# A change to a kernel

A Trainium2 kernel in Tile. Each change is traced through the code before it is run; then its result is given, and at the end why.

## The inputs

From the reference program:

~~~python
kernel_name = 'mk_xattn_ffn_d1_seqx_r4_08d96b'
~~~

The reference program's inputs, by name, type and shape:

~~~text
x: float32 [16, 256, 256]
ctx_1024: float32 [16, 256, 256]
L0_xattn_w_q: float32 [256, 256]
L0_xattn_w_k: float32 [256, 256]
L0_xattn_w_v: float32 [256, 256]
L0_xattn_w_o: float32 [256, 256]
L0_ffn_q_node_w: float32 [15, 256]
L0_ffn_q_node_b: float32 [15]
L0_ffn_q_w1: float32 [16, 256, 64]
L0_ffn_q_b1: float32 [16, 64]
L0_ffn_q_w2: float32 [16, 64, 256]
L0_ffn_q_b2: float32 [16, 256]
L0_ffn_k_node_w: float32 [15, 256]
L0_ffn_k_node_b: float32 [15]
L0_ffn_k_w1: float32 [16, 256, 64]
L0_ffn_k_b1: float32 [16, 64]
L0_ffn_k_w2: float32 [16, 64, 256]
L0_ffn_k_b2: float32 [16, 256]
L0_ffn_v_node_w: float32 [15, 256]
L0_ffn_v_node_b: float32 [15]
L0_ffn_v_w1: float32 [16, 256, 64]
L0_ffn_v_b1: float32 [16, 64]
L0_ffn_v_w2: float32 [16, 64, 256]
L0_ffn_v_b2: float32 [16, 256]
~~~

## The kernel

This version passes the check below. Parts that the changes do not touch are left out, as marked.

~~~python
from contextlib import ExitStack
import concourse.bass as bass
import concourse.tile as tile
from concourse import mybir
from concourse.masks import make_identity
from concourse._compat import with_exitstack
FP = mybir.dt.float32
BF = mybir.dt.bfloat16
I32 = mybir.dt.int32
AF = mybir.ActivationFunctionType
ALU = mybir.AluOpType
AX = mybir.AxisListType
P = 128
NB, S, D = 16, 256, 256
T = NB * S
NH, DH = 16, 16
HR = 32
G = P // HR
HCH = NH // G
NF, NL, NN, HW = 3, 16, 15, 64
PB = 2
TP = PB * S
NP = NB // PB
NT = TP // P
DC = D // P
HC = NL * HW // P
NJ = T // P + NL - 1
EPS = 1e-5
MASKED = -1e30
@with_exitstack
def xattn_ffn(ctx: ExitStack, tc: tile.TileContext, x, ctxT, wq, wk, wv, wo,
              node_w, node_b, w1, b1, w2, b2, out):
    nc = tc.nc
    PS = bass.MemoryType.PSUM
    ET = mybir.EngineType
    const = ctx.enter_context(tc.tile_pool(name="const", bufs=1))
    xs = [nc.dram_tensor(f"xs_{f}", (NL * (P + T), D), FP, kind="Internal").ap() for f in range(NF)]
    ys = [nc.dram_tensor(f"ys_{f}", (NJ * P, D), FP, kind="Internal").ap() for f in range(NF)]
    xres = const.tile([P, T // P, D], FP, tag="xres", name="xres")
    ident = const.tile([P, P], FP, tag="ident", name="ident")
    make_identity(nc, ident)
    later = const.tile([P, S], FP, tag="later", name="later")
# ... lines 43 to 45 left out
    own, first = [], []
    for e in range(2):
        for dst, n, row in ((own, DH, DH * e), (first, 1, DH * (1 - e))):
            t = const.tile([P, 1], FP, tag=f"rows{e}{n}", name=f"rows{e}{n}")
            with tc.tile_pool(name="setup", bufs=1) as pool:
                w = pool.tile([P, G, n], FP, tag=f"w{e}{n}", name=f"w{e}{n}")
# ... lines 52 to 57 left out
    for e in range(2):
        t = const.tile([P, 1], FP, tag=f"scaled{e}", name=f"scaled{e}")
        nc.vector.tensor_scalar(t, own[e], DH ** -0.5, None, ALU.mult)
        scaled.append(t)
    above = const.tile([P, P], BF, tag="above", name="above")
# ... lines 63 to 65 left out
    every = const.tile([P, P], BF, tag="every", name="every")
    nc.gpsimd.memset(every, 1.0)
    region = const.tile([P, NF, NL], FP, tag="region", name="region")
    nc.gpsimd.iota(region, pattern=[[0, NF], [P + T, NL]], base=P, channel_multiplier=0,
                   allow_small_or_imprecise_dtypes=True)
    number = const.tile([P, 1], FP, tag="number", name="number")
    nc.gpsimd.iota(number, pattern=[[0, 1]], base=0, channel_multiplier=1,
                   allow_small_or_imprecise_dtypes=True)
    leaves = const.tile([P, T // P, NF, NL], BF, tag="leaves", name="leaves")
    dest = const.tile([P, T // P, NF], FP, tag="dest", name="dest")
    dest_i = const.tile([P, T // P, NF], I32, tag="dest_i", name="dest_i")
    ones = const.tile([P, NT * NF, 1], FP, tag="ones", name="ones")
    nc.gpsimd.memset(ones, 1.0)
    parts = const.tile([P, 2 * NT], FP, tag="parts", name="parts")
    nc.gpsimd.memset(parts, -1.0 / D)
    eps = const.tile([P, 2 * NT], FP, tag="eps", name="eps")
    nc.gpsimd.memset(eps, EPS)
    tot = const.tile([P, NF * NL], FP, tag="tot", name="tot")
    follows = const.tile([P, NF, NL], FP, tag="follows", name="follows")
    nc.gpsimd.memset(follows, 1.0)
    nc.gpsimd.memset(follows[:, :, 0:1], 0.0)
    nb_sb = const.tile([P, 1], FP, tag="nb", name="nb_sb")
    nc.gpsimd.memset(nb_sb, 0.0)
    for e in range(2):
        nc.gpsimd.dma_start(out=nb_sb[HW * e:HW * e + NF * NN, :], in_=node_b.rearrange("o n -> n o"))
    leafw = ctx.enter_context(tc.tile_pool(name="leafw", bufs=2))
    AFTER = {"reuse_waits": "tile"}
    b1_sb = const.tile([HW, NF, NL // 2, 2], FP, tag="b1", name="b1_sb")
    for e in range(2):
        nc.gpsimd.dma_start(out=b1_sb[:, :, :, e],
                            in_=b1[e * HW:(e + 1) * HW, :].rearrange("h (f c) -> h f c", f=NF))
    w1_sb, w2_sb = {}, {}
    def leaf_weights(f, pool, engine):
        w1_sb[f] = pool.tile([P, DC, NL * HW], FP, tag="w1", name=f"w1_{f}")
        engine.dma_start(out=w1_sb[f], in_=w1[f].rearrange("(c p) n -> p c n", p=P))
        w2_sb[f] = pool.tile([HW + 1, NL, D], FP, tag="w2", name=f"w2_{f}")
        engine.dma_start(out=w2_sb[f][0:HW], in_=w2[f].rearrange("(l h) n -> h l n", h=HW))
        engine.dma_start(out=w2_sb[f][HW:HW + 1], in_=b2[f:f + 1])
    nc.scalar.preload_act_table_set("natural_log_exp_and_others")
    late = ctx.enter_context(tc.tile_pool(name="late", bufs=2))
    def first_stage(stack):
        one = stack.enter_context(tc.tile_pool(name="one", bufs=1))
        two = stack.enter_context(tc.tile_pool(name="two", bufs=2))
        three = stack.enter_context(tc.tile_pool(name="three", bufs=3))
        six = stack.enter_context(tc.tile_pool(name="six", bufs=6))
        ps = stack.enter_context(tc.tile_pool(name="ps_c", bufs=1, space=PS))
        banks = [[ps.tile([P, TP], FP, tag=f"b{i}{g}", name=f"bank{i}{g}") for g in range(G)] for i in range(2)]
        xts, cts = {}, {}
        def load_x(p):
            xts[p] = xres[:, p * NT:(p + 1) * NT, :]
            nc.sync.dma_start(out=xts[p], in_=x[p * TP:(p + 1) * TP, :].rearrange("(t p) d -> p t d", p=P))
        def load_ctx(p):
            cts[p] = two.tile([P, DC, TP], FP, tag="ctx", name=f"ctx_{p}")
            nc.sync.dma_start(out=cts[p], in_=ctxT[:, p * TP:(p + 1) * TP].rearrange("(c p) t -> p c t", p=P))
        load_x(0)
        load_ctx(0)
        def weight(name, src):
            t = one.tile([P, DC, src.shape[1]], FP, tag=name, name=name)
            nc.sync.dma_start(out=t, in_=src.rearrange("(c p) n -> p c n", p=P))
            return t
        wk_sb, wq_sb, wv_sb, wo_sb = (weight(n, w) for n, w in (("wk", wk), ("wq", wq), ("wv", wv), ("wo", wo)))
        nw_sb = one.tile([P, DC, HW], FP, tag="nw", name="nw")
# ... lines 128 to 130 left out
        for i in range(2):
            va = one.tile([P, NT, NH, HR], FP, tag=f"va{i}", name=f"va{i}")
# ... lines 133 to 135 left out
            mx = one.tile([P, 2, G, HR], FP, tag=f"mx{i}", name=f"mx{i}")
            nc.gpsimd.memset(mx, 0.0)
            mxs.append(mx)
        spots, used = [banks[0] + banks[1]], [0]
        def bank():
            used[0] += 1
            return spots[0][(used[0] - 1) % len(spots[0])]
        qTs, kTs, aTs, xns, xnTs, gos, ways, sofar = {}, {}, {}, {}, {}, {}, {}, {}
        sums = one.tile([P, 2 * NT], FP, tag="sums", name="sums")
        negm = one.tile([P, 2 * NT], FP, tag="negm", name="negm")
        squares = one.tile([P, 2 * NT], FP, tag="squares", name="squares")
        def add_up(p, tiles):
            for t in tiles:
                junk = two.tile([P, D], BF, tag="junka", name=f"junks_{p}_{t}")
                nc.scalar.activation(junk, xts[p][:, t, :], AF.Identity, accum_out=sums[:, t:t + 1])
        def means(a, b):
            nc.vector.tensor_tensor(negm[:, a:b], sums[:, a:b], parts[:, a:b], ALU.mult)
        def spread(k, p, tiles):
            for t in tiles:
                junk = two.tile([P, D], BF, tag="junka", name=f"junkq_{k}_{p}_{t}")
                nc.scalar.activation(junk, xts[p][:, t, :], AF.Square, bias=negm[:, 4 * k + t:4 * k + t + 1],
                                     accum_out=squares[:, 4 * k + t:4 * k + t + 1])
        scales, logs = {}, {}
        def roots(a, b, name):
            n = b - a
            ve = three.tile([P, 2 * NT], FP, tag="ve", name=f"ve{name}")[:, 0:n]
            nc.vector.scalar_tensor_tensor(ve, squares[:, a:b], 1.0 / D, eps[:, a:b], ALU.mult, ALU.add)
            ln = three.tile([P, 2 * NT], FP, tag="ln", name=f"ln{name}")[:, 0:n]
            nc.scalar.activation(ln, ve, AF.Ln)
            y = three.tile([P, 2 * NT], FP, tag="y0", name=f"y0{name}")[:, 0:n]
            nc.scalar.activation(y, ln, AF.Exp, scale=-0.5)
            logs[0] = ve, y
        def rstd(a, b, name):
            ve, y = logs[0]
            t = three.tile([P, 2 * NT], FP, tag="yt", name=f"yt{name}")[:, 0:b - a]
            nc.vector.tensor_tensor(t, ve, y, ALU.mult)
            nc.vector.scalar_tensor_tensor(t, t, -0.5, y, ALU.mult, ALU.mult)
            rs = two.tile([P, 2 * NT], FP, tag="rs", name=f"rs{name}")
            nc.vector.scalar_tensor_tensor(rs[:, a:b], t, 1.5, y, ALU.add, ALU.mult)
            nm = two.tile([P, 2 * NT], FP, tag="nm", name=f"nm{name}")
            nc.vector.tensor_tensor(nm[:, a:b], negm[:, a:b], rs[:, a:b], ALU.mult)
            scales[0] = rs, nm
        def normalise(k, p, tiles):
            kind = "ab"[k]
            if tiles[0] == 0:
                pool = late if k else one
                xns[kind, p] = pool.tile([P, NT, D], FP, tag="xn" + kind, name=f"xn{kind}{p}")
            rs, nm = scales[0]
            for t in tiles:
                i = 4 * k + t
                nc.gpsimd.tensor_scalar(xns[kind, p][:, t, :], xts[p][:, t, :], rs[:, i:i + 1], nm[:, i:i + 1],
                                        ALU.mult, ALU.add)
        def turn(kind, p, h):
            if h == 0:
                xnTs[kind, p] = one.tile([P, DC, TP], FP, tag="xnT" + kind, name=f"xnT{kind}_{p}")
            pt = bank().rearrange("p (c t) -> p c t", c=DC)
            for c in range(DC):
                for t in range(2):
                    nc.tensor.transpose(pt[:, c, t * P:(t + 1) * P], xns[kind, p][:, 2 * h + t, c * P:(c + 1) * P], ident)
            nc.scalar.copy(xnTs[kind, p][:, :, h * S:(h + 1) * S], pt)
        def project(p, m, w, src, dst, scale, bias):
            pk = bank()
            for d in range(DC):
                nc.tensor.matmul(pk, w[:, d, m * P:(m + 1) * P], src[:, d, :], start=(d == 0), stop=(d == DC - 1))
            for e in range(2):
                nc.scalar.activation(dst[:, 2 * m + e, :], pk, AF.Identity, scale=scale[e], bias=bias[e])
        def queries(p, m):
            if m == 0:
                qTs[p] = two.tile([P, HCH, TP], FP, tag="xqT", name=f"xqT_{p}")
            project(p, m, wq_sb, xnTs["a", p], qTs[p], scaled, (0.0, 0.0))
        def keys(p, m):
            if m == 0:
                kTs[p] = two.tile([P, HCH, TP], FP, tag="xkT", name=f"xkT_{p}")
                aTs[p] = two.tile([P, DC, TP], FP, tag="aT", name=f"aT_{p}")
            project(p, m, wk_sb, cts[p], kTs[p], own, first)
        def values(p, h):
            pv = bank()
            for t in range(2):
                for d in range(DC):
                    at = (2 * h + t) * P
                    nc.tensor.matmul(pv[:, t * D:(t + 1) * D], cts[p][:, d, at:at + P], wv_sb[:, d, :],
                                     start=(d == 0), stop=(d == DC - 1))
            nc.scalar.copy(vas[p % 2][:, 2 * h:2 * h + 2, :, 0:DH], pv.rearrange("p (t h d) -> p t h d", t=2, d=DH))
        def residual(p, h):
            po = bank()
            for t in range(2):
                for d in range(DC):
                    at = (2 * h + t) * P
                    nc.tensor.matmul(po[:, t * D:(t + 1) * D], aTs[p][:, d, at:at + P], wo_sb[:, d, :],
                                     start=(d == 0), stop=(d == DC - 1))
            for t in range(2):
                xt = xts[p][:, 2 * h + t, :]
                nc.vector.tensor_tensor_reduce(xt, po[:, t * D:(t + 1) * D], xt, 1.0, 0.0, ALU.add, ALU.add,
                                               sums[:, NT + 2 * h + t:NT + 2 * h + t + 1])
        turned_nodes, backs = {}, {}
        def nodes(p, a=0, n=NT):
            w = n // 2 * P
            pn = bank()[:, 0:w]
            for d in range(DC):
                for e in range(2):
                    at = a * P + e * w
                    nc.tensor.matmul(pn[HW * e:HW * e + HW], nw_sb[:, d, :], xnTs["b", p][:, d, at:at + w],
                                     start=(d == 0), stop=(d == DC - 1), skip_group_check=True)
            tn = one.tile([P, D], FP, tag="tn", name=f"tn_{p}_{a}")
            nc.scalar.activation(tn[:, 0:w], pn, AF.Identity, bias=nb_sb)
            turned_nodes[p, a] = tn
        def back(p, a=0, n=NT):
            tn = turned_nodes.pop((p, a))
            pt = bank()[:, 0:n * HW].rearrange("p (j r) -> p j r", r=P)
            for j in range(n // 2):
                nc.tensor.transpose(pt[:, j, :], tn[:, j * P:(j + 1) * P], ident)
            gos[p, a] = two.tile([P, NT, NF * NN], FP, tag="go", name=f"go_{p}_{a}")[:, 0:n]
            for e in range(2):
                nc.vector.tensor_scalar(gos[p, a][:, e * n // 2:(e + 1) * n // 2], pt[:, :, HW * e:HW * e + NF * NN], 0.0, None, ALU.is_ge)
        def route(p, levels, a=0, n=NT):
            t0 = p * NT + a
            go = gos[p, a].rearrange("p t (f n) -> p (t f) n", f=NF)
            for k in levels:
                if k == 8:
                    nxt = leaves[:, t0:t0 + n].rearrange("p t f (k e) -> p (t f) k e", e=2)
                else:
                    nxt = two.tile([P, NT * NF, k, 2], FP, tag=f"w{2 * k}", name=f"way{2 * k}_{p}_{a}")[:, 0:n * NF]
                way = ways.pop((p, a)) if k > 1 else ones[:, 0:n * NF]
                nc.vector.tensor_tensor(nxt[:, :, :, 1], way, go[:, :, k - 1:2 * k - 1], ALU.mult)
                nc.vector.tensor_tensor(nxt[:, :, :, 0], way, nxt[:, :, :, 1], ALU.subtract)
                ways[p, a] = nxt.rearrange("p t n e -> p t (n e)")
        def add_leaves(p, a=0, n=NT):
            t0 = p * NT + a
            for t in range(t0, t0 + n + (t0 + n == T // P - 2)):
                sofar[t] = six.tile([P, NF * NL], BF, tag="sofar", name=f"sofar_{t}")
                if t == 0:
                    nc.gpsimd.memset(sofar[t], 0.0)
                else:
                    nc.gpsimd.tensor_tensor(sofar[t], sofar[t - 1],
                                            leaves[:, t - 1].rearrange("p f l -> p (f l)"), ALU.add)
        rows = []
        ranks = {}
        def tile_leaves(t):
            return leaves[:, t].rearrange("p f l -> p (f l)")
        def totals():
            t = T // P - 2
            bank_of_totals = bank()
            for i, b in enumerate((sofar[t], tile_leaves(t), tile_leaves(t + 1))):
                nc.tensor.matmul(bank_of_totals[:, 0:NF * NL], every, b, start=(i == 0), stop=(i == 2))
            nc.vector.tensor_copy(tot, bank_of_totals[:, 0:NF * NL])
        def counts(p, a=0, n=NT):
# ... lines 282 to 289 left out
            rk = two.tile([P, NT, NF * NL], FP, tag="rk", name=f"rk_{t0}")[:, 0:n]
# ... lines 291 to 295 left out
        def places(p, a=0, n=NT):
            t0 = p * NT + a
            nc.vector.tensor_reduce(dest[:, t0:t0 + n].rearrange("p t f -> p (t f)"), ranks.pop((p, a)), AX.X, ALU.add)
            nc.vector.tensor_tensor(dest_i[:, t0:t0 + n], dest[:, t0:t0 + n], dest[:, t0:t0 + n], ALU.max)
            rows.extend((f, t0 + t, xns["b", p][:, a + t, :]) for f in range(NF) for t in range(n))
            rows.sort(key=lambda r: r[0] if r[1] >= (NP - 2) * NT else -1)
        scatters, ending = {f: [] for f in range(NF)}, [False]
        zero = one.tile([P, D], FP, tag="tn", name="zero")
        nc.gpsimd.memset(zero, 0.0)
        def zeros():
            for f in range(NF):
                z = nc.gpsimd.dma_start(out=xs[f].rearrange("(l r) d -> r l d", l=NL)[0:P],
                                        in_=zero.unsqueeze(1).to_broadcast([P, NL, D]))
                tc.add_to_no_dep_group(f"xs_{f}", z.ins)
                scatters[f].append(z)
        def send(n):
            if ending[0]:
                n = min(n, sum(f == 0 or t < (NP - 2) * NT for f, t, _ in rows))
            for f, t, row in rows[:n]:
                s = nc.gpsimd.indirect_dma_start(
                    out=xs[f], out_offset=bass.IndirectOffsetOnAxis(ap=dest_i[:, t, f:f + 1], axis=0),
                    in_=row, in_offset=None)
                if scatters[f]:
                    tc.declare_no_dep(s.ins, group=f"xs_{f}", reason="each token has a row of its own")
                tc.add_to_no_dep_group(f"xs_{f}", s.ins)
                scatters[f].append(s)
            del rows[:n]
        at2, probabilities = {}, {}
        def maxima(bk, p, b, c):
# ... lines 325 to 331 left out
            for g in range(G):
                for qt in range(2):
                    n = (qt + 1) * P
                    junk = two.tile([P, S], BF, tag="junk", name=f"junk_{p}_{b}_{c}_{qt}_{g}")
                    nc.vector.tensor_tensor_reduce(junk[:, 0:n], bk[g][:, qt * P:qt * P + n], later[:, S - n:], -1.0,
                                                   -MASKED, ALU.add, ALU.min, mxs[c % 2][:, qt, g, h:h + 1])
        def turn_max(bk, p, b, c):
            pm = bk[2][:, 0:S]
            for qt in range(2):
                nc.tensor.transpose(pm[:, qt * P:(qt + 1) * P], mxs[c % 2][:, qt].rearrange("p h r -> p (h r)"), ident)
            q = qTs[p][:, c, b * S:(b + 1) * S]
            nc.vector.tensor_tensor(q, pm, q, ALU.add)
        def probs(bk, p, b, c):
            q, k = qTs[p][:, c, b * S:(b + 1) * S], kTs[p][:, c, b * S:(b + 1) * S]
            for kt in range(2):
                for g in range(G):
                    r = slice(HR * g, HR * g + HR)
                    nc.tensor.matmul(bk[g][:, 0:3 * P].rearrange("p (k n) -> p k n", n=P)[:, kt:3 - kt:2 - kt, :],
                                     k[r, kt * P:(kt + 1) * P], q[r, kt * P:], start=True, stop=True)
            pT = two.tile([P, G, 3, P], FP, tag="pT", name=f"pT_{p}_{b}_{c}")
            pf = pT.rearrange("p g k n -> p g (k n)")
            for g in range(G):
                nc.scalar.activation(pf[:, g, :], bk[g][:, 0:3 * P], AF.Exp)
            probabilities[p, b, c] = pT
        def causal(p, b, c):
            pf = probabilities[p, b, c].rearrange("p g k n -> p g (k n)")
            nc.gpsimd.affine_select(out=pf[:, :, 0:S], in_=pf[:, :, 0:S], compare_op=ALU.is_ge, fill=0.0, base=0,
                                    pattern=[[0, G], [0, 2], [1, P]], channel_multiplier=-1)
        def weighted(bk, p, b, c):
# ... lines 361 to 368 left out
            tv = two.tile([P, S // HR, HR], FP, tag="tv", name=f"tv_{p}_{b}_{c}")
            nc.vector.transpose(tv.rearrange("p n r -> p (n r)"), av)
            rd = three.tile([P, S // HR], FP, tag="rd", name=f"rd_{p}_{b}_{c}")
            nc.vector.reciprocal(rd, tv[:, :, DH])
            m, e = divmod(c, 2)
            if e == 0:
                at2[b, m] = two.tile([P, S // HR, 2, DH], FP, tag="at2", name=f"at2_{p}_{b}_{m}")
# ... lines 376 to 378 left out
        def turned_back(p, b, c):
            m, e = divmod(c, 2)
            if e == 1:
                nc.vector.transpose(aTs[p][:, m, b * S:(b + 1) * S], at2[b, m].rearrange("p n e d -> p (n e d)"))
        STEPS = PB * HCH
# ... lines 384 to 387 left out
            def put(i, where, f, *args):
                plan[i][where].append(lambda: f(*args))
            def norm(i, k, q, tiles, name):
                a, b = 4 * k + tiles[0], 4 * k + tiles[-1] + 1
                put(i, 2, means, a, b)
                put(i, 2, spread, k, q, tiles)
                put(i, 2, roots, a, b, name)
                put(i, 2, rstd, a, b, name)
                put(i, 2, normalise, k, q, tiles)
# ... lines 397 to 498 left out
        LATER = {2: lambda: leaf_weights(0, leafw, nc.gpsimd), 12: lambda: leaf_weights(1, leafw, nc.gpsimd), 6: zeros}
# ... lines 500 to 544 left out
        def finish():
            send(len(rows))
            ending[0] = False
            return scatters, lambda: send(1), [xns["b", p] for p in range(NP - 2, NP)]
        return finish
    def tables(pool, psum):
        shape = [P, NF, NL]
        flat = lambda t: t.rearrange("p f l -> p (f l)")
        cnt = pool.tile(shape, I32, tag="cnt", name="cnt")
        nc.vector.tensor_scalar(flat(cnt), tot, float(P - 1), None, ALU.add)
        nc.vector.tensor_scalar(cnt, cnt, 7, None, ALU.logical_shift_right)
        end = pool.tile(shape, FP, tag="end", name="end")
        nc.vector.tensor_tensor_scan(flat(end), flat(follows), flat(cnt), 0.0, ALU.mult, ALU.add)
        past = pool.tile([P, NF, NL + 1], FP, tag="past", name="past")
        nc.vector.memset(past[:, :, 0:1], 1.0)
        nc.vector.tensor_scalar(past[:, :, 1:], end, number, None, ALU.is_le)
        shift = pool.tile(shape, FP, tag="shift", name="shift")
        nc.vector.scalar_tensor_tensor(flat(shift), flat(end), float(P), tot, ALU.mult, ALU.subtract)
        nc.vector.tensor_tensor(shift, shift, region, ALU.subtract)
        begin = pool.tile(shape, FP, tag="begin", name="begin")
        nc.vector.scalar_tensor_tensor(begin, number.to_broadcast([P, NF * NL]).rearrange("p (f l) -> p f l", l=NL),
                                       float(P), shift, ALU.mult, ALU.subtract)
        mine = pool.tile(shape, FP, tag="mine", name="mine")
        nc.vector.tensor_tensor(mine, past[:, :, 0:NL], past[:, :, 1:], ALU.subtract)
        tab = pool.tile([P, 2, NF], FP, tag="tab", name="tab")
        nc.vector.tensor_reduce(tab[:, 0, :], past[:, :, 1:NL], AX.X, ALU.add)
        rows = []
        for f in range(NF):
            own = pool.tile([P, NL], FP, tag=f"own{f}", name=f"own{f}")
            nc.vector.tensor_tensor_reduce(own, begin[:, f, :], mine[:, f, :], 1.0, 0.0, ALU.mult, ALU.add,
                                           tab[:, 1, f:f + 1])
            pr = psum.tile([1, 2, P // 2], FP, tag="h", name=f"prow_{f}")
            for i in range(2):
                nc.tensor.matmul(pr[:, i, :], tab[:, i, f:f + 1], ident[:, 0:P // 2], start=True, stop=True)
            row = pool.tile([1, 2, P // 2], I32, tag=f"row{f}", name=f"row{f}")
            nc.vector.tensor_copy(row, pr)
            rows.append(row)
        return rows, shift
    def second_stage(stack, scatters, send_one, rest):
        one = stack.enter_context(tc.tile_pool(name="f_one", bufs=1, **AFTER))
        three = stack.enter_context(tc.tile_pool(name="f_three", bufs=3, **AFTER))
        six = stack.enter_context(tc.tile_pool(name="f_six", bufs=6, **AFTER))
        ten = stack.enter_context(tc.tile_pool(name="f_ten", bufs=10, **AFTER))
        ps = stack.enter_context(tc.tile_pool(name="ps_f", bufs=2, space=PS, **AFTER))
        leaf_weights(2, one, nc.sync)
        NBUF = 4
        ws1_all = one.tile([P, NBUF, DC, P], FP, tag="ws1", name="ws1")
        hT_all = one.tile([HW + 1, NBUF, P], FP, tag="hT", name="hT")
        nc.gpsimd.memset(ws1_all[:, :, :, HW:], 0.0)
        nc.gpsimd.memset(hT_all[HW:], 1.0)
        ws1 = [ws1_all[:, i] for i in range(NBUF)]
        hT = [hT_all[:, i] for i in range(NBUF)]
        row, shift = tables(one, ps)
        spot_i = const.tile([P, NF, T // P], I32, tag="spot_i", name="spot_i")
        spot_of.append(spot_i)
        def spots(f):
            own = one.tile([P, T // P, NL], FP, tag="own", name=f"own_{f}")
            nc.vector.tensor_tensor(own, leaves[:, :, f, :],
                                    shift[:, f, :].unsqueeze(1).to_broadcast([P, T // P, NL]), ALU.mult)
            spot = one.tile([P, T // P], FP, tag="spot", name=f"spot_{f}")
            nc.vector.tensor_reduce(spot, own, AX.X, ALU.add)
            nc.vector.tensor_tensor(spot_i[:, f, :], spot, dest[:, :, f], ALU.add)
        why = "worked out on chip from counts, and clamped"
        work = [(f, j) for f in range(NF) for j in range(NJ)]
        xTs, ys_ps = {}, {}
        def fetch(i):
            f, j = work[i]
            at = nc.values_load(row[f][0:1, 1, j:j + 1], engines=[ET.SP], min_val=0, max_val=NL * (P + T) - P,
                                skip_runtime_bounds_check_because=why)
            xt = ten.tile([P, D], FP, tag="xt", name=f"xt_{f}_{j}")
            ld = nc.sync.dma_start(out=xt, in_=xs[f][bass.ds(at, P), :])
            for s in scatters[f]:
                tc.add_manual_dep(ld.ins, s.ins.name, mybir.DependencyInfo(
                    mybir.DependencyClass.Sync, mybir.DependencyReason.DATA), reason="any token may be read")
            return xt
        leaf_of = {}
        tick = one.tile([1, 1], FP, tag="tick", name="tick")
        def leaf(i, engine):
            f, j = work[i]
            return nc.values_load(row[f][0:1, 0, j:j + 1], engines=[engine], min_val=0, max_val=NL - 1,
                                  skip_runtime_bounds_check_because=why)
        def staged(i):
            f, j = work[i]
            w = w1_sb[f].rearrange("p c (l h) -> p c l h", h=HW)
            nc.vector.tensor_copy(ws1[i % NBUF][:, :, 0:HW],
                                  w[:, :, bass.ds(leaf(i, ET.DVE), 1), :].rearrange("p c l h -> p c (l h)"))
            leaf_of[i] = leaf(i, ET.PE)
        def turn(i, xt):
            if i % 2 == 0:
                xTs[i // 2] = ps.tile([P, 2, DC, P], FP, tag="x", name=f"px_{i}")
            pt = xTs[i // 2]
            for c in range(DC):
                nc.tensor.transpose(pt[:, i % 2, c, :], xt[:, c * P:(c + 1) * P], ident)
            if i % 2 or i == len(work) - 1:
                n = i % 2 + 1
                xT = three.tile([P, 2, DC, P], FP, tag="xT", name=f"xT_{i}")
                nc.scalar.copy(xT[:, 0:n], pt[:, 0:n])
                xTs[i // 2] = xT
        def layer1(i):
            ph = ps.tile([P, P], FP, tag="h", name=f"ph_{i}")
            w = ws1[i % NBUF]
            for c in range(DC):
                nc.tensor.matmul(ph, w[:, c, :], xTs[i // 2][:, i % 2, c, :], start=(c == 0), stop=(c == DC - 1))
            f, j = work[i]
            nc.scalar.activation(hT[i % NBUF][0:HW], ph[0:HW], AF.Relu,
                                 bias=b1_sb[:, f].rearrange("h c e -> h (c e)")[:, bass.ds(leaf(i, ET.Activation), 1)])
        def layer2(i):
            f, j = work[i]
            if j % 2 == 0:
                ys_ps[f, j // 2] = ps.tile([P, 2, D], FP, tag="y", name=f"py_{f}_{j}")
            py = ys_ps[f, j // 2]
            nc.tensor.matmul(py[:, j % 2, :], hT[i % NBUF],
                             w2_sb[f][:, bass.ds(leaf_of.pop(i), 1), :].rearrange("h l d -> h (l d)"),
                             start=True, stop=True)
            if j % 2 or j == NJ - 1:
                n = j % 2 + 1
                y = six.tile([P, 2, D], FP, tag="y", name=f"y_{f}_{j}")
                nc.vector.tensor_copy(y[:, 0:n], py[:, 0:n])
                j0 = j - j % 2
                nc.sync.dma_start(out=ys[f][j0 * P:(j + 1) * P, :].rearrange("(t p) d -> p t d", p=P), in_=y[:, 0:n])
        AHEAD = 9
        fetched = {i: fetch(i) for i in range(AHEAD)}
        for i in range(len(work) + 4):
            if i + AHEAD < len(work):
                fetched[i + AHEAD] = fetch(i + AHEAD)
            if i in (NJ, NJ + 4, NJ + 8):
                spots((i - NJ) // 4)
            if i < len(work):
                staged(i)
                turn(i, fetched.pop(i))
            if 0 <= i - 2 < len(work):
                layer1(i - 2)
            if 0 <= i - 3 < len(work):
                layer2(i - 3)
            f, j = divmod(i, NJ)
            if f == 0 and i % 2 == 0 and 4 <= i < 40 or 0 < f < NF and j >= 7 and j % 5:
                nc.gpsimd.tensor_copy(tick, hT[(i - 2) % NBUF][0:1, 0:1])
                if f == 0:
                    send_one()
                else:
                    next(rest, None)
        assert next(rest, rest) is rest
    def gathers(pool, sent):
        for f in range(2):
            old = [w1_sb[f].rearrange("p c (t d) -> p (c t) d", d=D)] + (sent if f else [])
            old = [t[:, i] for t in old for i in range(t.shape[1])]
            room = 2 * NB - len(old)
            for t in range(2 * NB):
                got[f, t] = gather(pool.tile([P, D], FP, tag=f"g{f}", bufs=room, name=f"g_{f}_{t}") if t < room
                                   else old[t - room], f, t)
                yield
    def gather(g, f, t):
        nc.gpsimd.indirect_dma_start(
            out=g, out_offset=None, in_=ys[f],
            in_offset=bass.IndirectOffsetOnAxis(ap=spot_of[0][:, f, t:t + 1], axis=0))
        return g
    def third_stage(stack, pool):
        two = stack.enter_context(tc.tile_pool(name="a_two", bufs=2, **AFTER))
        three = stack.enter_context(tc.tile_pool(name="a_three", bufs=3, **AFTER))
        ps = stack.enter_context(tc.tile_pool(name="ps_a", bufs=2, space=PS, **AFTER))
        def v(t):
            if t < n:
                got[2, t] = gather(pool.tile([P, D], FP, tag="g2", bufs=6, name=f"g_2_{t}"), 2, t)
        def turn(b, f):
            pt = ps.tile([P, DC, S], FP, tag="t", name=f"pt_{f}_{b}")
            for i in range(2):
                g = got.pop((f, 2 * b + i))
                for c in range(DC):
                    nc.tensor.transpose(pt[:, c, i * P:(i + 1) * P], g[:, c * P:(c + 1) * P], ident)
            tT = two.tile([P, DC, S], FP, tag=f"T{f}", name=f"T_{f}_{b}")
            (nc.scalar.copy if f else nc.vector.tensor_copy)(tT, pt)
            return tT
        def probs(b, qt, qT, kT):
            pz = ps.tile([P, S], FP, tag="z", name=f"pz_{b}_{qt}")
            for d in range(DC):
                nc.tensor.matmul(pz, qT[:, d, qt * P:(qt + 1) * P], kT[:, d, :],
                                 start=(d == 0), stop=(d == DC - 1))
            mx = three.tile([P, 1], FP, tag="fmx", name=f"fmx_{b}_{qt}")
            nc.vector.tensor_reduce(mx, pz, AX.X, ALU.max)
            nc.vector.tensor_scalar(mx, mx, -D ** -0.5, None, ALU.mult)
            pr = three.tile([P, S], FP, tag="pr", name=f"pr_{b}_{qt}")
            den = three.tile([P, 1], FP, tag="den", name=f"den_{b}_{qt}")
            nc.scalar.activation(pr, pz, AF.Exp, bias=mx, scale=D ** -0.5, accum_out=den)
            rd = three.tile([P, 1], FP, tag="frd", name=f"frd_{b}_{qt}")
            nc.vector.reciprocal(rd, den)
            return pr, rd
        def turned(b, qt, pr):
            pt = ps.tile([P, 2, P], FP, tag="u", name=f"ptf_{b}_{qt}")
            for kt in range(2):
                nc.tensor.transpose(pt[:, kt, :], pr[:, kt * P:(kt + 1) * P], ident)
            pT = two.tile([P, 2, P], FP, tag="fpT", name=f"fpT_{b}_{qt}")
            nc.scalar.copy(pT, pt)
            return pT
        def result(b, qt, pT, rd, v):
            t = 2 * b + qt
            po = ps.tile([P, D], FP, tag="o", name=f"po3_{t}")
            for kt in range(2):
                nc.tensor.matmul(po, pT[:, kt, :], v[kt], start=(kt == 0), stop=(kt == 1))
            ot = three.tile([P, D], FP, tag="ot", name=f"ot_{t}")
            nc.vector.scalar_tensor_tensor(ot, po, rd, xres[:, t, :], ALU.mult, ALU.add)
            nc.sync.dma_start(out=out[t * P:(t + 1) * P, :], in_=ot)
# ... lines 746 to 749 left out
        for i in range(n + 2):
            b, qt = divmod(i, 2)
            v(i + 2)
            if i < n:
                made[i] = probs(b, qt, *turns[b])
                if b + 1 < NB:
                    turns.setdefault(b + 1, []).append(turn(b + 1, qt))
            if 0 < i <= n:
                pTs[i - 1] = turned(*divmod(i - 1, 2), made[i - 1][0])
# ... lines 759 to 765 left out
        with tc.manual_schedule(engines={ET.PE, ET.DVE, ET.Activation, ET.Pool}):
            finish = first_stage(stack)
        scatters, send_one, sent = finish()
    pool = ctx.enter_context(tc.tile_pool(name="gather", bufs=2, **AFTER))
    rest = gathers(pool, sent)
    with ExitStack() as stack:
        with tc.manual_schedule(engines={ET.PE, ET.DVE, ET.Pool}):
            second_stage(stack, scatters, send_one, rest)
    with tc.manual_schedule(engines={ET.PE, ET.Pool}):
        third_stage(ctx, pool)
def kernel(**inputs):
    import numpy as np
    import concourse.bacc as bacc
    from concourse.bass_utils import run_bass_kernel_spmd
    def laid(a):
        return np.ascontiguousarray(np.asarray(a))
    f = [{n: np.asarray(inputs[f"L0_ffn_{k}_{n}"]) for n in
          ("node_w", "node_b", "w1", "b1", "w2", "b2")} for k in "qkv"]
    arrays = {
        "x": laid(np.asarray(inputs["x"]).reshape(T, D)),
        "ctxT": laid(np.asarray(inputs["ctx_1024"]).reshape(T, D).T),
        "wq": laid(np.asarray(inputs["L0_xattn_w_q"]).T),
        "wk": laid(np.asarray(inputs["L0_xattn_w_k"]).T),
        "wv": laid(np.asarray(inputs["L0_xattn_w_v"]).T),
        "wo": laid(np.asarray(inputs["L0_xattn_w_o"]).T),
        "node_w": laid(np.concatenate([w["node_w"] for w in f]).T),
        "node_b": laid(np.concatenate([w["node_b"] for w in f])[None]),
        "w1": laid(np.stack([w["w1"].transpose(1, 0, 2).reshape(D, NL * HW) for w in f])),
        "b1": laid(np.stack([w["b1"].reshape(HC, P) for w in f]).reshape(NF * HC, P).T),
        "w2": laid(np.stack([w["w2"].reshape(NL * HW, D) for w in f])),
        "b2": laid(np.stack([w["b2"] for w in f])),
    }
    nc = bacc.Bacc("TRN2", target_bir_lowering=False, num_devices=1)
    args = [nc.dram_tensor(f"in_{n}", a.shape, mybir.dt.from_np(a.dtype), kind="ExternalInput").ap()
            for n, a in arrays.items()]
    args.append(nc.dram_tensor("out", (T, D), FP, kind="ExternalOutput").ap())
    with tile.TileContext(nc) as tc:
        xattn_ffn(tc, *args)
    r = run_bass_kernel_spmd(nc, [{f"in_{n}": a for n, a in arrays.items()}], core_ids=[0])
    return np.asarray(r.results[0]["out"]).reshape(NB, S, D)
~~~

## The check

Each version is built for the chip and then run in the instruction-level simulator with its race detector on. The run must end, and the outputs must be finite and agree with the reference within bounds. A version can fail by a data race, a semaphore race, a deadlock, NaN or inf, wrong values, a read of memory that it has not written, or a refusal by the build. The simulator fills memory that was never written with NaN and refuses most reads of bytes that still belong to an earlier tile. Tile gives a tile its slot at its first write; tiles of one tag take their slots in the order in which the code first writes them, while other ready work may be reordered; a deadlock over slots is found when the kernel is built.

## Change 1, to the kernel above

~~~diff
--- before.py
+++ after.py
@@ -24,7 +24,8 @@
 NT = TP // P
 DC = D // P
 HC = NL * HW // P
-NJ = T // P + NL - 1
+NJ = T // P + NL // 2
+NJ1 = NJ - NL // 2
 EPS = 1e-5
 MASKED = -1e30
 @with_exitstack
@@ -68,8 +69,14 @@
     region = const.tile([P, NF, NL], FP, tag="region", name="region")
     nc.gpsimd.iota(region, pattern=[[0, NF], [P + T, NL]], base=P, channel_multiplier=0,
                    allow_small_or_imprecise_dtypes=True)
-    number = const.tile([P, 1], FP, tag="number", name="number")
-    nc.gpsimd.iota(number, pattern=[[0, 1]], base=0, channel_multiplier=1,
+    number = []
+    for e, (base, by) in enumerate(((0, 1), (2 * NJ - 1, -1))):
+        t = const.tile([P, 1], FP, tag=f"number{e}", name=f"number{e}")
+        nc.gpsimd.iota(t, pattern=[[0, 1]], base=base, channel_multiplier=by,
+                       allow_small_or_imprecise_dtypes=True)
+        number.append(t)
+    name_of = const.tile([P, 2, NL], FP, tag="name_of", name="name_of")
+    nc.gpsimd.iota(name_of, pattern=[[0, 2], [1, NL]], base=0, channel_multiplier=0,
                    allow_small_or_imprecise_dtypes=True)
     leaves = const.tile([P, T // P, NF, NL], BF, tag="leaves", name="leaves")
     dest = const.tile([P, T // P, NF], FP, tag="dest", name="dest")
@@ -81,19 +88,22 @@
     eps = const.tile([P, 2 * NT], FP, tag="eps", name="eps")
     nc.gpsimd.memset(eps, EPS)
     tot = const.tile([P, NF * NL], FP, tag="tot", name="tot")
-    follows = const.tile([P, NF, NL], FP, tag="follows", name="follows")
+    follows = const.tile([P, NF, 2, NL], FP, tag="follows", name="follows")
     nc.gpsimd.memset(follows, 1.0)
-    nc.gpsimd.memset(follows[:, :, 0:1], 0.0)
+    nc.gpsimd.memset(follows[:, :, :, 0:1], 0.0)
+    past = const.tile([P, NF, 2, NL + 1], FP, tag="past", name="past")
+    nc.gpsimd.memset(past[:, :, :, 0:1], 1.0)
     nb_sb = const.tile([P, 1], FP, tag="nb", name="nb_sb")
     nc.gpsimd.memset(nb_sb, 0.0)
     for e in range(2):
         nc.gpsimd.dma_start(out=nb_sb[HW * e:HW * e + NF * NN, :], in_=node_b.rearrange("o n -> n o"))
     leafw = ctx.enter_context(tc.tile_pool(name="leafw", bufs=2))
     AFTER = {"reuse_waits": "tile"}
-    b1_sb = const.tile([HW, NF, NL // 2, 2], FP, tag="b1", name="b1_sb")
-    for e in range(2):
-        nc.gpsimd.dma_start(out=b1_sb[:, :, :, e],
-                            in_=b1[e * HW:(e + 1) * HW, :].rearrange("h (f c) -> h f c", f=NF))
+    b1_sb = const.tile([P, NF, NL // 2, 2], FP, tag="b1", name="b1_sb")
+    for h in range(2):
+        for e in range(2):
+            nc.gpsimd.dma_start(out=b1_sb[h * HW:(h + 1) * HW, :, :, e],
+                                in_=b1[e * HW:(e + 1) * HW, :].rearrange("h (f c) -> h f c", f=NF))
     w1_sb, w2_sb = {}, {}
     def leaf_weights(f, pool, engine):
         w1_sb[f] = pool.tile([P, DC, NL * HW], FP, tag="w1", name=f"w1_{f}")
@@ -548,45 +558,59 @@
             return scatters, lambda: send(1), [xns["b", p] for p in range(NP - 2, NP)]
         return finish
     def tables(pool, psum):
-        shape = [P, NF, NL]
-        flat = lambda t: t.rearrange("p f l -> p (f l)")
-        cnt = pool.tile(shape, I32, tag="cnt", name="cnt")
-        nc.vector.tensor_scalar(flat(cnt), tot, float(P - 1), None, ALU.add)
-        nc.vector.tensor_scalar(cnt, cnt, 7, None, ALU.logical_shift_right)
+        shape = [P, NF, 2, NL]
+        flat = lambda t: t.rearrange("p f k l -> p (f k l)")
+        per = lambda t: t.rearrange("p (f l) -> p f l", f=NF)
+        H = P // 2
+        up = pool.tile(shape, I32, tag="up", name="up")
+        for k in range(2):
+            nc.vector.tensor_scalar(up[:, :, k, :], per(tot), float((k + 1) * H - 1), None, ALU.add)
+        nc.vector.tensor_scalar(up, up, 7, None, ALU.logical_shift_right)
+        cnt = pool.tile(shape, FP, tag="cnt", name="cnt")
+        nc.vector.tensor_scalar(cnt[:, :, 0, :], up[:, :, 0, :], 2.0, None, ALU.mult)
+        nc.vector.tensor_tensor(cnt[:, :, 1, :], up[:, :, 1, :], up[:, :, 0, :], ALU.subtract)
         end = pool.tile(shape, FP, tag="end", name="end")
         nc.vector.tensor_tensor_scan(flat(end), flat(follows), flat(cnt), 0.0, ALU.mult, ALU.add)
-        past = pool.tile([P, NF, NL + 1], FP, tag="past", name="past")
-        nc.vector.memset(past[:, :, 0:1], 1.0)
-        nc.vector.tensor_scalar(past[:, :, 1:], end, number, None, ALU.is_le)
-        shift = pool.tile(shape, FP, tag="shift", name="shift")
-        nc.vector.scalar_tensor_tensor(flat(shift), flat(end), float(P), tot, ALU.mult, ALU.subtract)
-        nc.vector.tensor_tensor(shift, shift, region, ALU.subtract)
+        begun = pool.tile(shape, FP, tag="begun", name="begun")
+        nc.vector.tensor_tensor(begun, end, cnt, ALU.subtract)
+        base = pool.tile([P, NF, NL], FP, tag="base", name="base")
+        nc.vector.tensor_tensor(base, cnt[:, :, 0, :], cnt[:, :, 1, :], ALU.add)
+        nc.vector.scalar_tensor_tensor(base, base, -float(H), region, ALU.mult, ALU.add)
+        nc.vector.tensor_tensor(base, base, per(tot), ALU.add)
+        for k in range(2):
+            nc.vector.tensor_scalar(past[:, :, k, 1:], end[:, :, k, :], number[k], None, ALU.is_le)
+        mine = end
+        nc.vector.tensor_tensor(mine, past[:, :, :, 0:NL], past[:, :, :, 1:], ALU.subtract)
+        shift = pool.tile([P, NF, NL], FP, tag="shift", name="shift")
+        nc.vector.scalar_tensor_tensor(shift, begun[:, :, 0, :], float(H), base, ALU.mult, ALU.subtract)
         begin = pool.tile(shape, FP, tag="begin", name="begin")
-        nc.vector.scalar_tensor_tensor(begin, number.to_broadcast([P, NF * NL]).rearrange("p (f l) -> p f l", l=NL),
-                                       float(P), shift, ALU.mult, ALU.subtract)
-        mine = pool.tile(shape, FP, tag="mine", name="mine")
-        nc.vector.tensor_tensor(mine, past[:, :, 0:NL], past[:, :, 1:], ALU.subtract)
+        nc.vector.scalar_tensor_tensor(begin[:, :, 0, :], number[0].to_broadcast([P, NF * NL])
+                                       .rearrange("p (f l) -> p f l", f=NF), float(H), shift, ALU.mult, ALU.subtract)
+        nc.vector.scalar_tensor_tensor(begin[:, :, 1, :], cnt[:, :, 0, :], float(H), base, ALU.mult, ALU.add)
         tab = pool.tile([P, 2, NF], FP, tag="tab", name="tab")
-        nc.vector.tensor_reduce(tab[:, 0, :], past[:, :, 1:NL], AX.X, ALU.add)
         rows = []
         for f in range(NF):
-            own = pool.tile([P, NL], FP, tag=f"own{f}", name=f"own{f}")
-            nc.vector.tensor_tensor_reduce(own, begin[:, f, :], mine[:, f, :], 1.0, 0.0, ALU.mult, ALU.add,
-                                           tab[:, 1, f:f + 1])
-            pr = psum.tile([1, 2, P // 2], FP, tag="h", name=f"prow_{f}")
+            own = pool.tile([P, 2, 2, NL], FP, tag="own_tab", name=f"own_tab{f}")
+            for i, of in enumerate((name_of, begin[:, f])):
+                nc.vector.tensor_tensor_reduce(own[:, i], of, mine[:, f], 1.0, 0.0, ALU.mult, ALU.add,
+                                               tab[:, i, f:f + 1])
+            pr = psum.tile([1, 2, 2 * NJ], FP, tag="r", bufs=1, name=f"prow_{f}")
             for i in range(2):
-                nc.tensor.matmul(pr[:, i, :], tab[:, i, f:f + 1], ident[:, 0:P // 2], start=True, stop=True)
-            row = pool.tile([1, 2, P // 2], I32, tag=f"row{f}", name=f"row{f}")
+                nc.tensor.matmul(pr[:, i, :], tab[:, i, f:f + 1], ident[:, 0:2 * NJ], start=True, stop=True)
+            row = pool.tile([1, 2, 2 * NJ], I32, tag=f"row{f}", name=f"row{f}")
             nc.vector.tensor_copy(row, pr)
             rows.append(row)
-        return rows, shift
+        more = pool.tile([P, NF, NL], FP, tag="more", name="more")
+        nc.vector.tensor_scalar(more, begun[:, :, 1, :], -float(H), float(H * (2 * NJ - 1)), ALU.mult, ALU.add)
+        nc.vector.tensor_tensor(more, more, begin[:, :, 1, :], ALU.subtract)
+        nc.vector.tensor_tensor(more, more, shift, ALU.subtract)
+        return rows, shift, begin[:, :, 1, :], more
     def second_stage(stack, scatters, send_one, rest):
         one = stack.enter_context(tc.tile_pool(name="f_one", bufs=1, **AFTER))
         three = stack.enter_context(tc.tile_pool(name="f_three", bufs=3, **AFTER))
         six = stack.enter_context(tc.tile_pool(name="f_six", bufs=6, **AFTER))
         ten = stack.enter_context(tc.tile_pool(name="f_ten", bufs=10, **AFTER))
         ps = stack.enter_context(tc.tile_pool(name="ps_f", bufs=2, space=PS, **AFTER))
-        leaf_weights(2, one, nc.sync)
         NBUF = 4
         ws1_all = one.tile([P, NBUF, DC, P], FP, tag="ws1", name="ws1")
         hT_all = one.tile([HW + 1, NBUF, P], FP, tag="hT", name="hT")
@@ -594,41 +618,55 @@
         nc.gpsimd.memset(hT_all[HW:], 1.0)
         ws1 = [ws1_all[:, i] for i in range(NBUF)]
         hT = [hT_all[:, i] for i in range(NBUF)]
-        row, shift = tables(one, ps)
+        row, shift, limit, more = tables(one, ps)
         spot_i = const.tile([P, NF, T // P], I32, tag="spot_i", name="spot_i")
         spot_of.append(spot_i)
         def spots(f):
-            own = one.tile([P, T // P, NL], FP, tag="own", name=f"own_{f}")
-            nc.vector.tensor_tensor(own, leaves[:, :, f, :],
-                                    shift[:, f, :].unsqueeze(1).to_broadcast([P, T // P, NL]), ALU.mult)
+            wide = [P, T // P, NL]
+            of = lambda t: t[:, f, :].unsqueeze(1).to_broadcast(wide)
+            own = one.tile(wide, FP, tag="own", name=f"own_{f}")
             spot = one.tile([P, T // P], FP, tag="spot", name=f"spot_{f}")
-            nc.vector.tensor_reduce(spot, own, AX.X, ALU.add)
-            nc.vector.tensor_tensor(spot_i[:, f, :], spot, dest[:, :, f], ALU.add)
+            yield nc.vector.tensor_tensor(own, dest[:, :, f].unsqueeze(2).to_broadcast(wide), of(limit), ALU.is_ge)
+            yield nc.vector.tensor_tensor(own, own, of(more), ALU.mult)
+            yield nc.vector.tensor_tensor(own, own, of(shift), ALU.add)
+            yield nc.vector.tensor_tensor(own, own, leaves[:, :, f, :], ALU.mult)
+            yield nc.vector.tensor_reduce(spot, own, AX.X, ALU.add)
+            yield nc.vector.tensor_tensor(spot_i[:, f, :], spot, dest[:, :, f], ALU.add)
         why = "worked out on chip from counts, and clamped"
-        work = [(f, j) for f in range(NF) for j in range(NJ)]
+        order = [j for k in range(NJ - NJ1) for j in (4 * k, 4 * k + 1, 4 * k + 2, 4 * k + 3, NJ1 + k)]
+        work = [(f, j) for f in range(NF) for j in order]
         xTs, ys_ps = {}, {}
+        def halves(j):
+            return range(2 if j >= NJ1 else 1)
         def fetch(i):
             f, j = work[i]
-            at = nc.values_load(row[f][0:1, 1, j:j + 1], engines=[ET.SP], min_val=0, max_val=NL * (P + T) - P,
-                                skip_runtime_bounds_check_because=why)
             xt = ten.tile([P, D], FP, tag="xt", name=f"xt_{f}_{j}")
-            ld = nc.sync.dma_start(out=xt, in_=xs[f][bass.ds(at, P), :])
-            for s in scatters[f]:
-                tc.add_manual_dep(ld.ins, s.ins.name, mybir.DependencyInfo(
-                    mybir.DependencyClass.Sync, mybir.DependencyReason.DATA), reason="any token may be read")
+            n = P // len(halves(j))
+            for e in halves(j):
+                at = nc.values_load(row[f][0:1, 1, 2 * j + e:2 * j + e + 1], engines=[ET.SP], min_val=0,
+                                    max_val=NL * (P + T) - P, skip_runtime_bounds_check_because=why)
+                ld = nc.sync.dma_start(out=xt[e * n:(e + 1) * n], in_=xs[f][bass.ds(at, n), :])
+                for s in scatters[f]:
+                    tc.add_manual_dep(ld.ins, s.ins.name, mybir.DependencyInfo(
+                        mybir.DependencyClass.Sync, mybir.DependencyReason.DATA), reason="any token may be read")
             return xt
-        leaf_of = {}
+        leaf_of, second = {}, {}
         tick = one.tile([1, 1], FP, tag="tick", name="tick")
-        def leaf(i, engine):
+        def leaf(i, e, engine):
             f, j = work[i]
-            return nc.values_load(row[f][0:1, 0, j:j + 1], engines=[engine], min_val=0, max_val=NL - 1,
+            return nc.values_load(row[f][0:1, 0, 2 * j + e:2 * j + e + 1], engines=[engine], min_val=0, max_val=NL - 1,
                                   skip_runtime_bounds_check_because=why)
         def staged(i):
             f, j = work[i]
             w = w1_sb[f].rearrange("p c (l h) -> p c l h", h=HW)
-            nc.vector.tensor_copy(ws1[i % NBUF][:, :, 0:HW],
-                                  w[:, :, bass.ds(leaf(i, ET.DVE), 1), :].rearrange("p c l h -> p c (l h)"))
-            leaf_of[i] = leaf(i, ET.PE)
+            for e in halves(j):
+                l = leaf(i, e, ET.DVE)
+                nc.vector.tensor_copy(ws1[i % NBUF][:, :, e * HW:(e + 1) * HW],
+                                      w[:, :, bass.ds(l, 1), :].rearrange("p c l h -> p c (l h)"))
+            leaf_of[i] = leaf(i, 0, ET.PE)
+            if j >= NJ1:
+                second[i] = one.tile([HW + 1, D], FP, tag="second", name=f"second_{i}")
+                nc.vector.tensor_copy(second[i], w2_sb[f][:, bass.ds(l, 1), :].rearrange("h l d -> h (l d)"))
         def turn(i, xt):
             if i % 2 == 0:
                 xTs[i // 2] = ps.tile([P, 2, DC, P], FP, tag="x", name=f"px_{i}")
@@ -646,29 +684,41 @@
             for c in range(DC):
                 nc.tensor.matmul(ph, w[:, c, :], xTs[i // 2][:, i % 2, c, :], start=(c == 0), stop=(c == DC - 1))
             f, j = work[i]
-            nc.scalar.activation(hT[i % NBUF][0:HW], ph[0:HW], AF.Relu,
-                                 bias=b1_sb[:, f].rearrange("h c e -> h (c e)")[:, bass.ds(leaf(i, ET.Activation), 1)])
+            n = P // len(halves(j))
+            b = b1_sb[:, f].rearrange("h c e -> h (c e)")
+            for e in halves(j):
+                r = slice(e * HW, (e + 1) * HW)
+                nc.scalar.activation(hT[i % NBUF][0:HW, e * n:(e + 1) * n], ph[r, e * n:(e + 1) * n], AF.Relu,
+                                     bias=b[r, bass.ds(leaf(i, e, ET.Activation), 1)])
         def layer2(i):
             f, j = work[i]
-            if j % 2 == 0:
-                ys_ps[f, j // 2] = ps.tile([P, 2, D], FP, tag="y", name=f"py_{f}_{j}")
-            py = ys_ps[f, j // 2]
-            nc.tensor.matmul(py[:, j % 2, :], hT[i % NBUF],
-                             w2_sb[f][:, bass.ds(leaf_of.pop(i), 1), :].rearrange("h l d -> h (l d)"),
-                             start=True, stop=True)
-            if j % 2 or j == NJ - 1:
-                n = j % 2 + 1
+            k = j % 2 if j < NJ1 else 0
+            if k == 0:
+                ys_ps[0] = ps.tile([P, 2, D], FP, tag="y", name=f"py_{f}_{j}")
+            py = ys_ps[0]
+            n = P // len(halves(j))
+            l = leaf_of.pop(i)
+            for e in halves(j):
+                nc.tensor.matmul(py[e * n:(e + 1) * n, k, :], hT[i % NBUF][:, e * n:(e + 1) * n],
+                                 second[i] if e else w2_sb[f][:, bass.ds(l, 1), :].rearrange("h l d -> h (l d)"),
+                                 start=True, stop=True, skip_group_check=(n < P))
+            if k or j >= NJ1:
+                n = k + 1
                 y = six.tile([P, 2, D], FP, tag="y", name=f"y_{f}_{j}")
                 nc.vector.tensor_copy(y[:, 0:n], py[:, 0:n])
-                j0 = j - j % 2
+                j0 = j - k
                 nc.sync.dma_start(out=ys[f][j0 * P:(j + 1) * P, :].rearrange("(t p) d -> p t d", p=P), in_=y[:, 0:n])
+        SPOTS, placing = {20: 0, NJ + 20: 1, NJ + 28: 2}, [iter(())]
         AHEAD = 9
         fetched = {i: fetch(i) for i in range(AHEAD)}
         for i in range(len(work) + 4):
             if i + AHEAD < len(work):
                 fetched[i + AHEAD] = fetch(i + AHEAD)
-            if i in (NJ, NJ + 4, NJ + 8):
-                spots((i - NJ) // 4)
+            if i == 8:
+                leaf_weights(2, one, nc.sync)
+            if i in SPOTS:
+                placing[0] = spots(SPOTS[i])
+            next(placing[0], None)
             if i < len(work):
                 staged(i)
                 turn(i, fetched.pop(i))
@@ -677,13 +727,12 @@
             if 0 <= i - 3 < len(work):
                 layer2(i - 3)
             f, j = divmod(i, NJ)
-            if f == 0 and i % 2 == 0 and 4 <= i < 40 or 0 < f < NF and j >= 7 and j % 5:
+            if f == 0 and i % 2 == 0 and 4 <= i or 0 < f < NF and j % 5 and (j > 5 or f == 2):
                 nc.gpsimd.tensor_copy(tick, hT[(i - 2) % NBUF][0:1, 0:1])
                 if f == 0:
                     send_one()
                 else:
-                    next(rest, None)
-        assert next(rest, rest) is rest
+                    next(rest)
     def gathers(pool, sent):
         for f in range(2):
             old = [w1_sb[f].rearrange("p c (t d) -> p (c t) d", d=D)] + (sent if f else [])
@@ -698,7 +747,7 @@
             out=g, out_offset=None, in_=ys[f],
             in_offset=bass.IndirectOffsetOnAxis(ap=spot_of[0][:, f, t:t + 1], axis=0))
         return g
-    def third_stage(stack, pool):
+    def third_stage(stack, pool, rest):
         two = stack.enter_context(tc.tile_pool(name="a_two", bufs=2, **AFTER))
         three = stack.enter_context(tc.tile_pool(name="a_three", bufs=3, **AFTER))
         ps = stack.enter_context(tc.tile_pool(name="ps_a", bufs=2, space=PS, **AFTER))
@@ -750,6 +799,8 @@
         for i in range(n + 2):
             b, qt = divmod(i, 2)
             v(i + 2)
+            if i % 3 == 2:
+                next(rest, None)
             if i < n:
                 made[i] = probs(b, qt, *turns[b])
                 if b + 1 < NB:
@@ -769,10 +820,10 @@
     pool = ctx.enter_context(tc.tile_pool(name="gather", bufs=2, **AFTER))
     rest = gathers(pool, sent)
     with ExitStack() as stack:
-        with tc.manual_schedule(engines={ET.PE, ET.DVE, ET.Pool}):
+        with tc.manual_schedule(engines={ET.PE, ET.DVE, ET.Pool, ET.SP}):
             second_stage(stack, scatters, send_one, rest)
     with tc.manual_schedule(engines={ET.PE, ET.Pool}):
-        third_stage(ctx, pool)
+        third_stage(ctx, pool, rest)
 def kernel(**inputs):
     import numpy as np
     import concourse.bacc as bacc
~~~

### Trace

1. Hunks in order.
 - Constants: NJ goes from 47 to 32+8 = 40; NJ1 = 32 is new.
 - const: `number` becomes two iotas; `name_of` is new; `follows` gains a dim; `past` moves here.
 - `b1_sb` goes to 128 partitions, with four DMAs.
 - `tables`: counts are in 64-row halves; new tiles `up`, `begun`, `base`, `more`, `own_tab`; PSUM tag "r" with bufs=1.
 - `second_stage`: `leaf_weights(2)` moves to i==8; `spots` is a generator; `order`, `halves` and `second` are new; fetch, staged, layer1 and layer2 work per half; the gather condition changes.
 - `third_stage` drains `rest`; SP joins the manual engines.

2. Counts. `up` is (c+63)>>7 and (c+127)>>7, so cnt0 = 2·up0 and cnt1 = up1−up0. For c=130: up0=1, up1=2, so 2 halves plus 1 single. For c=200: up0=2, up1=2, so 4 and 0. The sum is always ceil(c/64). Over 16 leaves the total is at most (4096+16·63)/64 = 79.75, so 79 halves against 2·NJ = 80. Do singles land in a full slot? There are at most 16, counted down from 79, so positions 64..79, j 32..39. Full tiles can pass position 64, but there each half has its own leaf and address. The two ends do not meet.

3. Addresses. `base` = region + tot − 64·ceil(c/64), at worst 63 rows before the leaf's region, inside the P rows that `zeros` fills. `begin0 = number*64 − shift` = base + 64·(number − begun0); `begin1` = base + 64·cnt0. An unowned slot has `mine` 0 in both kinds, hence leaf 0 and row 0: rows 0..127 of xs, also zeroed. For p ≥ 80 `number[1]` is negative and marks leaf 0, but only `ident[:, 0:2 * NJ]` columns are taken. Closed.

4. `mine = end`: is `end` read afterwards? `begun` and both `past` writes precede the subtraction, and `shift`, `begin`, `more` use `begun`. `past[..., 0:1]` gets 1.0 from the const memset; the rest is written for both k. The scan restarts at each (f,k) through the zeroed `follows` column. Closed.

5. Spots. For dest ≥ limit the result is dest + more + shift = dest + 64·(79 − begun1) − begin1, exactly the ys row of the single half. With cnt1 = 0 the limit is region+tot, above any dest. `limit`, `more` and `shift` are written only in `tables`. The six DVE steps run at i=20..25, 60..65 and 68..73; the last writes `spot_i`.

6. Order. `order` gives 0,1,2,3,32,4,5,6,7,33,…,31,39: all 40, with each even/odd pair finished before a paired-half tile. `ys_ps[0]` therefore names the right tile. All ys rows are written. x pairing follows i, and 120 is even.

7. Half tile compute. `staged` writes both column halves of ws1; a later full tile leaves old weights in columns 64..127, but reads `ph[0:HW]` only. layer1 for e=1 reads `ph[64:128, 64:128]` with bias from `b_sb` partitions 64..127, which the second pair of `b1_sb` DMAs writes, and writes hT partitions 0..63. Correction: that tensor is `b1_sb`. layer2 puts e=1 at `py[64:128]`: a legal column-tile start. Does its start flag spoil e=0? The Trainium skill's PSUM page makes the cleared region bank × written quadrants and clears bits, not data; each output has one matmul. Closed.

8. `second` has one slot: written in iteration i, read by layer2 at i+3, written again at i+5. PE and DVE keep code order, so the release precedes. `l` after the loop is the e=1 leaf, the one wanted. All 65 partitions of w2 are loaded, the bias row included. ws1 with NBUF=4: staged(i) follows layer1(i−4), issued at i−2.

9. PSUM: x, h, y take two banks each and "r" one: 7 of 8. prow_1's matmul waits for the copy of prow_0, which precedes it on DVE.

10. SP in code order: can it block itself? fetch(i+9) needs the xt slot of i−1, freed by turn(i−1), issued in the previous iteration. The ys store at i waits on work i−3, whose x was fetched long before. First fetch of f=1 is at i=31, f=2 at i=71. Remaining scatters are 16 (f=1,2 × 8 tiles); sends at even i 4..38 number 18: f=1 ends at i=18, f=2 at i=34. So `scatters[f]` is complete when the manual dependencies are drawn. No cycle.

11. Gathers. f=1: j 6..39 without multiples of five, 28; f=2: 32. Total 60 of 64; `next(rest)` cannot exhaust. Last ys[0] store is issued at i=42, first gather at i=46; ys[1] ends at i=82, its gathers start at i=86, after `spot_i[:,1]` at 65. The first 24 f=0 gathers use pool tiles; the rest overwrite w1_sb[0], last staged at 39. The remaining four (f=1, t=28..31) go at third-stage i=2,5,8,11. The `turn` call in the loop first needs b=14 at i=26. third_stage is partly left out, but this closes on the printed call.

12. SBUF, bytes per partition, rounding small tiles to 32. Printed const about 40960; leafw 49152; late 8192; gather (24+16+6)·1024 = 47104. f_one: weights 24576, ws1 4096, hT 2048, tables 4704, own/spot/tick/second 3232, sum 38656. f_three 6144, f_six 12288, f_ten 10240. Total 212736 against about 208 KiB = 212992 from the Trainium skill's SBUF page. That fits narrowly if g2 is reserved this early. The old total was about 209184. Unprinted const tiles or a builder's own constants could tip it; the printed lines show none over. A separate `mine` would add 384 and overflow, which the reuse of `end` avoids.

13. Weighing. Arithmetic, lifetimes, SP order and gather counts close. The one residual is space, a narrow fit on the printed tiles. The riskiest new access is the e=1 path through `second` and `py[64:128]`, closed by the five-iteration spacing in `order` and one matmul per output. Forecast: it passes, with a build refusal for space the main alternative.

Verdict before the run: it passes the check (chance of passing: 73 in 100).

### Result

The version passed the check.

## Why change 1 passed

A near version deadlocked:

~~~text
DeadlockException: Deadlock detected!
Tile w2_9_5733 (needed by I-5734, InstTensorCopy from kernel.py::665) is waiting for a slot of tag 'w2' of pool 'f_one' (bufs=1); all of that tag's slots are held by w2_2_5691.
If the tiles on a line above must be live at the same time, raise bufs= for their tag or give some of them another tag.
  line 849, in kernel: with tile.TileContext(nc) as tc:
~~~

From that version to this one:

~~~diff
--- before.py
+++ after.py
@@ -574,14 +574,18 @@
         begun = pool.tile(shape, FP, tag="begun", name="begun")
         nc.vector.tensor_tensor(begun, end, cnt, ALU.subtract)
+        base = pool.tile([P, NF, NL], FP, tag="base", name="base")
+        nc.vector.tensor_tensor(base, cnt[:, :, 0, :], cnt[:, :, 1, :], ALU.add)
+        nc.vector.scalar_tensor_tensor(base, base, -float(H), region, ALU.mult, ALU.add)
+        nc.vector.tensor_tensor(base, base, per(tot), ALU.add)
         for k in range(2):
             nc.vector.tensor_scalar(past[:, :, k, 1:], end[:, :, k, :], number[k], None, ALU.is_le)
-        mine = pool.tile(shape, FP, tag="mine", name="mine")
+        mine = end
         nc.vector.tensor_tensor(mine, past[:, :, :, 0:NL], past[:, :, :, 1:], ALU.subtract)
         shift = pool.tile([P, NF, NL], FP, tag="shift", name="shift")
-        nc.vector.scalar_tensor_tensor(shift, begun[:, :, 0, :], float(H), region, ALU.mult, ALU.subtract)
+        nc.vector.scalar_tensor_tensor(shift, begun[:, :, 0, :], float(H), base, ALU.mult, ALU.subtract)
         begin = pool.tile(shape, FP, tag="begin", name="begin")
         nc.vector.scalar_tensor_tensor(begin[:, :, 0, :], number[0].to_broadcast([P, NF * NL])
                                        .rearrange("p (f l) -> p f l", f=NF), float(H), shift, ALU.mult, ALU.subtract)
-        nc.vector.scalar_tensor_tensor(begin[:, :, 1, :], cnt[:, :, 0, :], float(H), region, ALU.mult, ALU.add)
+        nc.vector.scalar_tensor_tensor(begin[:, :, 1, :], cnt[:, :, 0, :], float(H), base, ALU.mult, ALU.add)
         tab = pool.tile([P, 2, NF], FP, tag="tab", name="tab")
         rows = []
@@ -662,5 +666,5 @@
             leaf_of[i] = leaf(i, 0, ET.PE)
             if j >= NJ1:
-                second[i] = one.tile([HW + 1, D], FP, tag="w2", name=f"w2_{i}")
+                second[i] = one.tile([HW + 1, D], FP, tag="second", name=f"second_{i}")
                 nc.vector.tensor_copy(second[i], w2_sb[f][:, bass.ds(l, 1), :].rearrange("h l d -> h (l d)"))
         def turn(i, xt):
~~~

The riskiest place is `second[i]`, a tile added to pool `f_one`, which has bufs=1 and also receives `leaf_weights(2, one, nc.sync)` at `i == 8`. That call allocates under tags "w1" and "w2", and `w2_sb[2]` must live until work 119 is done, since f=2 is work 80 to 119.

The line that keeps this right is `second[i] = one.tile([HW + 1, D], FP, tag="second", name=f"second_{i}")`. With a tag of its own, the slot is passed only among the half-tile copies: written in iteration i, read by `layer2` in iteration i+3, rewritten in iteration i+5.

The near version wrote `tag="w2", name=f"w2_{i}"`. Its first such tile, at i=4, came before the weights. The weights took the single slot at i=8, and work 9 (j=33) then asked for it. The message names both: `w2_9_5733` waits while `w2_2_5691` holds all of the tag's slots. The copy of work 9 stands on DVE ahead of every f=2 use, and those uses must end before the weights release the slot, so nothing can move.

The deciding rule, that tiles of one tag in a pool share its bufs slots, comes from Tile and is confirmed by the message. The near version gave no program.

On a chip. No chip run of this version is shown, and a pass in the simulator leaves that open.

The trace in hindsight. The forecast was right. Step 8 decided it: one slot, five iterations between writes and a read at i+3 hold for tag "second". It never asked whether that tag is shared with `leaf_weights(2, one, nc.sync)`, the point on which the near version broke.

No step's conclusion is false. Step 4 is loose in one place: `begin` reads `begun` only through `shift`, and its second kind reads `cnt` and `base` instead.

Step 12 recounts to 212736 bytes, but its narrow margin and the claimed overflow rest on g2 being reserved early, and the margin also on unprinted tiles adding nothing. The pass settles that the build found space, not the margin. Step 10's 16 remaining scatters rest on left-out lines that set `ending`, and step 5 on the unprinted `counts`; the run supports both outcomes.

To carry over. When a change adds a tile to a bufs=1 pool, or moves a weight load into a loop over that pool, compare its tag with every other tag in the pool, helper calls included, and check that no holder of the slot lives past the next request.
